# A change to a kernel

A Trainium2 kernel in Tile for eight cores. Each change is traced through the code before it is run; then its result is given, and at the end why.

## The inputs

From the reference program:

~~~python
kernel_name = 'mk_adj_ffn_d1_adj_r2_2548f5'
_drawn_inputs = setup_float32
def setup_float32(seed: int=0):
    np.random.seed(seed)
    _w = jnp.asarray
    def _rec_inputs():
        import jax
        import jax.numpy as jnp
        _gk = jax.random.key(0)
        x = -0.0002928 + 1 * jax.random.normal(jax.random.fold_in(_gk, 1), (8192, 128), jnp.float32)
        _w = (1.0 + jnp.arange(8192, dtype=jnp.float32)) ** (-0.5)
        _w = _w / _w.mean()
        _pij = jnp.clip(0.000488281 * _w[:, None] * _w[None, :], 0.0, 1.0)
        _a = jax.random.uniform(jax.random.fold_in(_gk, 2), (8192, 8192)) < _pij
        _a = jnp.logical_or(_a, jnp.eye(8192, dtype=bool))
        _af = _a.astype(jnp.float32)
        _af = _af * jax.random.uniform(jax.random.fold_in(_gk, 3), (8192, 8192), jnp.float32, 0.05, 6.10351e-05)
        adj = _af
        return (x, adj)
    x, adj = _rec_inputs()
    def _L0_gnn_setup():
        import jax, jax.numpy as jnp
        import numpy as np
        N_NODES = 8192
        D_FEAT = 128
        key = jax.random.key(0)
        k1, k2, k3, k4 = jax.random.split(key, 4)
        X = jax.random.normal(k1, (N_NODES, D_FEAT), dtype=jnp.float32)
        A_hat = jax.random.uniform(k2, (N_NODES, N_NODES), dtype=jnp.float32) / N_NODES
        w = jax.random.uniform(k3, (N_NODES,), dtype=jnp.float32)
        W_agg = jax.random.normal(k4, (D_FEAT, D_FEAT), dtype=jnp.float32) / np.sqrt(D_FEAT)
        return {'X': X, 'A_hat': A_hat, 'w': w, 'W_agg': W_agg}
    _L0_gnn_all = _L0_gnn_setup()
    _L0_gnn_in = {k: v for k, v in _L0_gnn_all.items() if k in ('w', 'W_agg')}
    del _L0_gnn_all
    def _L0_ffn_setup():
        import jax, jax.numpy as jnp
        import numpy as np
        C = 128
        HID = 512
        E = 8
        TEMP = 1.0
        key = jax.random.key(0)
        ks = jax.random.split(key, 7)
        x = jax.random.normal(ks[0], (8, 8192, C), dtype=jnp.float32)
        W1 = jax.random.normal(ks[1], (C, HID), dtype=jnp.float32) * 0.02
        b1 = jnp.zeros((HID,), dtype=jnp.float32)
        Wg = jax.random.normal(ks[2], (HID, E), dtype=jnp.float32) * 0.02
        bg = jnp.zeros((E,), dtype=jnp.float32)
        Wd = jax.random.normal(ks[3], (E, HID, C), dtype=jnp.float32) * 0.02
        bd = jnp.zeros((E, C), dtype=jnp.float32)
        return {'x': x, 'W1': W1, 'b1': b1, 'Wg': Wg, 'bg': bg, 'Wd': Wd, 'bd': bd}
    _L0_ffn_all = _L0_ffn_setup()
    _L0_ffn_in = {k: v for k, v in _L0_ffn_all.items() if k in ('W1', 'b1', 'Wg', 'bg', 'Wd', 'bd')}
    del _L0_ffn_all
    return {'x': x, 'adj': adj, 'L0_gnn_w': _L0_gnn_in['w'], 'L0_gnn_W_agg': _L0_gnn_in['W_agg'], 'L0_ffn_W1': _L0_ffn_in['W1'], 'L0_ffn_b1': _L0_ffn_in['b1'], 'L0_ffn_Wg': _L0_ffn_in['Wg'], 'L0_ffn_bg': _L0_ffn_in['bg'], 'L0_ffn_Wd': _L0_ffn_in['Wd'], 'L0_ffn_bd': _L0_ffn_in['bd']}
def setup_float32(seed=0):
    import zlib
    import numpy as np
    out = dict(_drawn_inputs(seed))
    spreads = {'L0_ffn_b1': (0.0, 0.8), 'L0_ffn_bg': (0.0, 0.594), 'L0_ffn_bd': (0.0, 0.8)}
    factors = {'L0_ffn_W1': 6.929, 'L0_ffn_Wg': 6.729, 'L0_ffn_Wd': 8.0}
    for name, (base, spread) in spreads.items():
        noise = np.random.default_rng([zlib.crc32(name.encode()), seed]).standard_normal(out[name].shape)
        drawn = base * np.exp(spread * noise) if base else spread * noise
        out[name] = jnp.asarray(drawn.astype(out[name].dtype))
    for name, factor in factors.items():
        out[name] = (out[name] * factor).astype(out[name].dtype)
    return out
def setup_inputs():
    return {k: jnp.asarray(v).astype(jnp.bfloat16) for k, v in setup_float32(0).items()}
~~~

## The kernel

This version passes the check below. Parts that the changes do not touch are left out, as marked.

~~~python
import numpy as np
import concourse.bass as bass
import concourse.tile as tile
from concourse import mybir
from concourse.libnrt import (
    PhysicalAddress,
    get_dma_mask_from_physical,
    logical_to_physical_core_id,
)
F32 = mybir.dt.float32
BF16 = mybir.dt.bfloat16
F16 = mybir.dt.float16
I32 = mybir.dt.int32
U32 = mybir.dt.uint32
ACTF = mybir.ActivationFunctionType
ALU = mybir.AluOpType
AX = mybir.AxisListType
N = 8192
D = 128
HID = 512
E = 8
ROWS = N // 8
NT = ROWS // 128
# ... lines 24 to 31 stand in the diff
        "L0_gnn_w": (("core_a", "core_b", "hbm"),),
    }
def kernel(tc, ins, outs):
    nc = tc.nc
    x, adj = ins["x"], ins["adj"]
    out = outs[0]
    ET = mybir.EngineType
    ident_dram = nc.inline_tensor(np.eye(128, dtype=np.float32), name="ident_c")
    iota_dram = nc.inline_tensor(
        np.tile(np.arange(8, dtype=np.float32), (128, 1)), name="iota_c"
    )
    from contextlib import ExitStack
# ... lines 44 to 53 stand in the diff
        ps_m = ep(tc.psum_pool(name="ps_m", bufs=2))
        ep(tc.manual_schedule(engines={ET.PE, ET.Activation, ET.DVE, ET.SP, ET.Pool}))
        pid_a = nc.scalar.partition_id()
        pid_s = nc.sync.partition_id()
        pid_g = nc.gpsimd.partition_id()
        xq = x.rearrange("(q r) d -> q r d", q=4)
        xo = const.tile([128, NS, D], BF16, name="xo")
        for q in range(4):
            eng, pid = ((nc.scalar, pid_a), (nc.sync, pid_s))[q % 2]
            eng.dma_start(
                out=xo[32 * q : 32 * q + 32].rearrange("p (c e) d -> p c (e d)", e=2),
                in_=xq[q, bass.ds(pid * (32 * NS) + 32 * LOC, 32 * NS), :].rearrange(
                    "(c j e) d -> j c (e d)", j=32, e=2
                ),
            )
        ident = const.tile([128, 128], F32, name="ident")
        nc.scalar.dma_start(out=ident[:], in_=ident_dram[:])
        xs = const.tile([128, 64, D], BF16, name="xs")
        def load_xs(t0, n):
            for q in range(4):
                nc.sync.dma_start(
                    out=xs[32 * q : 32 * q + 32, t0 : t0 + n, :].rearrange(
                        "p (c e) d -> p c (e d)", e=2
                    ),
                    in_=xq[q, 32 * t0 : 32 * (t0 + n), :].rearrange(
                        "(c j e) d -> j c (e d)", j=32, e=2
                    ),
                )
        a_tiles = []
        def load_a(ci, f0):
            t0, nt, F = CHUNKS[ci]
            a = apool.tile([128, 4096], BF16, name="a")
            for q in range(4):
                nc.sync.dma_start(
                    out=a[32 * q : 32 * q + 32, 0 : nt * 4 * F].rearrange(
                        "p (g f) -> p g f", f=F
                    ),
                    in_=adj[
                        t0 * 128 : (t0 + nt) * 128,
                        q * 2048 + f0 : q * 2048 + f0 + F,
                    ].rearrange("(i g) f -> i g f", i=32),
                )
            a_tiles.append(a)
        PIECES = [
            (ci, f0) for ci in range(len(CHUNKS)) for f0 in range(0, 2048, CHUNKS[ci][2])
        ]
        xr = const.tile([128, NT, D], BF16, name="xr")
        gw = const.tile([128, NT], BF16, name="gw")
        wagg = const.tile([128, D], BF16, name="wagg")
        w1 = const.tile([128, HID], BF16, name="w1")
        b1 = const.tile([128, 4], BF16, name="b1")
        wg = const.tile([128, 4, E], BF16, name="wg")
        bg = const.tile([128, E], BF16, name="bg")
# ... lines 107 to 119 stand in the diff
        nc.vector.memset(warm[:], 0.0)
        one = const.tile([128, 1], F32, name="one")
        nc.vector.memset(one[:], 1.0)
        nc.scalar.activation(one[:], one[:], ACTF.Sqrt)
        pool_loads = [
            (xr[:, t0 : t0 + nt, :].rearrange("p t d -> p (t d)"),
             x[bass.ds(pid_g * ROWS + t0 * 128, nt * 128), :].rearrange(
                 "(p t) d -> p (t d)", t=nt))
            for t0, nt, _ in CHUNKS
        ] + [
            (gw[:, t0 : t0 + nt],
             ins["L0_gnn_w"][t0 * 128 : (t0 + nt) * 128].rearrange("(p t) -> p t", t=nt))
            for t0, nt, _ in CHUNKS
        ]
        for o_, i_ in pool_loads:
            nc.gpsimd.dma_start(out=o_, in_=i_)
        def load_weights():
            nc.gpsimd.dma_start(out=wagg[:], in_=ins["L0_gnn_W_agg"][:, :])
            nc.gpsimd.dma_start(out=w1[:], in_=ins["L0_ffn_W1"][:, :])
            nc.gpsimd.dma_start(
                out=b1[:], in_=ins["L0_ffn_b1"][:].rearrange("(p h) -> p h", h=4)
            )
            nc.gpsimd.dma_start(
                out=wg[:], in_=ins["L0_ffn_Wg"][:, :].rearrange("(p h) e -> p h e", h=4)
            )
            nc.gpsimd.dma_start(
                out=bg[:], in_=ins["L0_ffn_bg"][:].unsqueeze(0).broadcast_to([128, E])
            )
            nc.gpsimd.dma_start(out=bd[:], in_=ins["L0_ffn_bd"][:, :])
            nc.gpsimd.dma_start(out=iota8[:], in_=iota_dram[:])
        def rstd(dst, var, n):
# ... lines 151 to 167 stand in the diff
        mv_o = const.tile([128, NS, 2], F32, name="mv_o")
        bs_l = const.tile([128, LOC, 6], F32, name="bs_l")
        mv_l = const.tile([128, LOC, 2], F32, name="mv_l")
        def bn(src, bs, lo, hi):
            for t in range(lo, hi):
                nc.vector.bn_stats(bs[:, t, :], src[:, t, :])
        def aggr(bs, mv, lo, hi):
            for t in range(lo, hi):
                nc.vector.bn_aggr(mv[:, t, :], bs[:, t, :])
        def root(mv, st, lo, hi):
            nc.vector.tensor_scalar(st[:, lo:hi], mv[:, lo:hi, 1], EPS, None, ALU.add)
            nc.scalar.activation(st[:, lo:hi], st[:, lo:hi], ACTF.Sqrt)
        def finish(mv, st, n, lo, hi):
            nc.vector.reciprocal(st[:, lo:hi], st[:, lo:hi])
            nc.vector.scalar_tensor_tensor(
                st[:, n + lo : n + hi], mv[:, lo:hi, 0], -1.0, st[:, lo:hi],
                ALU.mult, ALU.mult,
            )
        bn(xo, bs_o, 0, NS)
        aggr(bs_o, mv_o, 0, NS)
        root(mv_o, st_own, 0, NS)
        bn(xs, bs_l, 0, 3)
        finish(mv_o, st_own, NS, 0, NS)
        pst = ps_m.tile([128, 128], F32, name="pst", tag="m")
        nc.tensor.transpose(pst[0 : 2 * NS, :], st_own[:], ident[:])
        st_snd = const.tile([2 * NS, 128], F32, name="st_snd")
        bn(xs, bs_l, 3, 6)
        nc.vector.tensor_copy(st_snd[:], pst[0 : 2 * NS, :])
# ... lines 196 to 226 stand in the diff
        xn = const.tile([128, 64, D], F16, name="xn")
        st_all = const.tile([128, 8, 2 * NS], F32, name="st_all")
        def normalise(t):
            if t < LOC:
                rr, nb = st_loc[:, t : t + 1], st_loc[:, LOC + t : LOC + t + 1]
            else:
                r, k = (t - LOC) // NS, (t - LOC) % NS
                rr, nb = st_all[:, r, k : k + 1], st_all[:, r, NS + k : NS + k + 1]
            if t % 2 == 0:
                nc.scalar.activation(
                    xn[:, t, :], xs[:, t, :], ACTF.Identity, bias=nb, scale=rr
                )
            else:
                nc.gpsimd.tensor_scalar(
                    xn[:, t, :], xs[:, t, :], rr, nb, ALU.mult, ALU.add
                )
        st_rcv = const.tile([2 * NS, 8, 128], F32, name="st_rcv")
        with tc.collective(replica_groups=GROUPS, shared_outs=[st_rcv[:]], sems=1) as cc:
            (rs,) = cc.sems
            inc = cc.remote_dma_broadcast_einops(
                st_rcv[:], st_snd[:], remote_sem=rs, repeat="R p f -> S p R f"
# ... lines 248 to 265 stand in the diff
        th = const.tile([128, NT], F32, name="th")
        sg = const.tile([128, NT], F32, name="sg")
        oms = const.tile([128, NT], F32, name="oms")
# ... lines 269 to 523 stand in the diff
            for arm in tc.SwitchCoreId([ET.Pool]):
                lg_ = arm.logical
                rank = lg_ % 8
                phys = [
                    logical_to_physical_core_id(
                        lg_ - rank + r, arm.node_id_4 & 1, trn_type="TRN2"
                    )
                    for r in range(8)
                ]
                masks = [get_dma_mask_from_physical(phys[r], phys[0]) for r in range(8)]
                total = sum(m.bit_count() for m in masks[1:])
                outv = out.rearrange("(r n) d -> r n d", r=8)
                def store(t0, nt, lo, hi, src):
                    nc.gpsimd.dma_start(
                        out=outv[lo:hi, t0 * 128 : (t0 + nt) * 128, :].rearrange(
                            "r (p t) d -> p r (t d)", t=nt
                        ),
                        in_=src.rearrange("p r t d -> p r (t d)"),
                    )
                if rank == 0:
                    cc.wait_entry_barrier(synchronizes=[land[:]])
                    for (s0, sn), ls in zip(SENDS, cc.sems):
                        mine = [c for c in CHUNKS if s0 <= c[0] < s0 + sn]
                        for t0, nt, _ in mine:
                            store(t0, nt, 0, 1, osb[:, t0 : t0 + nt, :].unsqueeze(1))
                        cc.wait_inc(ls, total, acquire=[land[:, :, s0 : s0 + sn, :]])
                        for t0, nt, _ in mine:
                            store(t0, nt, 1, 8, land[:, 1:8, t0 : t0 + nt, :])
                else:
                    pa0 = PhysicalAddress.from_phys(phys[0])
                    for (s0, sn), ls in zip(SENDS, cc.sems):
                        cc.remote_dma(
                            land[:, rank, s0 : s0 + sn, :],
                            osb[:, s0 : s0 + sn, :],
# ... lines 558 to 562 left out
~~~

## The check

Each version is built for the chip and then run in the instruction-level simulator with its race detector on. The run must end, and the outputs must be finite and agree with the reference within bounds. A version can fail by a data race, a semaphore race, a deadlock, NaN or inf, wrong values, a read of memory that it has not written, or a refusal by the build. The simulator fills memory that was never written with NaN and refuses most reads of bytes that still belong to an earlier tile. Tile gives a tile its slot at its first write; tiles of one tag take their slots in the order in which the code first writes them, while other ready work may be reordered; a deadlock over slots is found when the kernel is built. The race detector takes semaphore waits and drains, with what follows from them, as order. Queue order serves between TensorE's matmuls and transposes, except in the row-tile case below; on another engine it does not order a compute instruction's write after an earlier compute instruction's read, whatever the distance. It also counts as data races, when nothing orders them, two engines on one PSUM bank and 32-partition quadrant, reads included; two matmuls from different row tiles of one tiling mode into one bank and quadrant; and two Pool instructions in which different Q7 cores both read or both write the same 16 partitions, the cores being counted from each operand's start partition. A wait on an engine's compute instruction covers its earlier compute instructions. Most reads of SBUF or PSUM bytes last written under another tensor's name are refused, padding included.

## Change 1, to the kernel above

~~~diff
--- before.py
+++ after.py
@@ -24,8 +24,66 @@
 EPS = 1e-5
 GROUPS = [list(range(8))]
 LOC = 16
+MAXR = 256
+APOOL, ATPOOL = 6, 5
 NS = (64 - LOC) // 8
-CHUNKS = [(0, 3, 256), (3, 2, 512), (5, 2, 512), (7, 1, 512)]
+CHUNKS = [(0, 2, 512), (2, 2, 512), (4, 2, 512), (6, 1, 512), (7, 1, 512)]
+class Plan:
+    HOP = 0.17
+    def __init__(self, free, slots):
+        self.ops, self.free, self.slots = [], dict(free), dict(slots)
+    def add(self, eng, dur, prio, emit, deps=(), acq=(), rel=(), after=0.0, lat=0.0):
+        op = dict(eng=eng, dur=dur, prio=(prio, len(self.ops)), emit=emit, acq=acq,
+                  rel=rel, deps=[d for d in deps if d is not None], after=after, lat=lat,
+                  start=None)
+        self.ops.append(op)
+        return op
+    def run(self):
+        todo, slots, rels, free = list(self.ops), dict(self.slots), [], dict(self.free)
+        now, order = 0.0, []
+        while todo:
+            for t, p in [r for r in rels if r[0] <= now + 1e-9]:
+                slots[p] += 1
+            rels = [r for r in rels if r[0] > now + 1e-9]
+            nxt = [r[0] for r in rels]
+            busy = set()
+            for op in sorted(todo, key=lambda o: o["prio"]):
+                if op["eng"] in busy:
+                    continue
+                if any(d["start"] is None for d in op["deps"]):
+                    if op["eng"] == "SP":
+                        busy.add("SP")
+                    continue
+                ready = max(
+                    [op["after"], free[op["eng"]]]
+                    + [d["start"] + d["dur"] + d["lat"] + (self.HOP if d["eng"] != op["eng"] else 0.06)
+                       for d in op["deps"]]
+                )
+                if ready > now + 1e-9:
+                    nxt.append(ready)
+                    if op["eng"] == "SP":
+                        busy.add("SP")
+                    continue
+                if any(slots[p] <= 0 for p in op["acq"]):
+                    if op["eng"] == "SP":
+                        busy.add("SP")
+                    continue
+                for p in op["acq"]:
+                    slots[p] -= 1
+                op["start"] = now
+                free[op["eng"]] = now + op["dur"]
+                for p in op["rel"]:
+                    rels.append((now + op["dur"] + self.HOP, p))
+                    nxt.append(now + op["dur"] + self.HOP)
+                nxt.append(now + op["dur"])
+                busy.add(op["eng"])
+                order.append(op)
+                todo.remove(op)
+            if todo:
+                nxt = [t for t in nxt if t > now + 1e-9]
+                assert nxt, "the plan cannot run"
+                now = min(nxt)
+        return order
 def input_shard_spec():
     return {
         "adj": (("core_a", "core_b", "hbm"), None),
@@ -44,10 +102,11 @@
     with ExitStack() as es:
         ep = es.enter_context
         const = ep(tc.sbuf_pool(name="const", bufs=1))
-        apool = ep(tc.sbuf_pool(name="apool", bufs=6))
-        atpool = ep(tc.sbuf_pool(name="atpool", bufs=5))
+        apool = ep(tc.sbuf_pool(name="apool", bufs=APOOL))
+        atpool = ep(tc.sbuf_pool(name="atpool", bufs=ATPOOL))
         wk = ep(tc.sbuf_pool(name="wk", bufs=2))
         sm = ep(tc.sbuf_pool(name="sm", bufs=3))
+        zp = ep(tc.sbuf_pool(name="zp", bufs=3))
         ps_y = ep(tc.psum_pool(name="ps_y", bufs=2))
         ps_e = ep(tc.psum_pool(name="ps_e", bufs=2))
         ps_h = ep(tc.psum_pool(name="ps_h", bufs=2))
@@ -107,13 +166,6 @@
         bd = const.tile([E, D], BF16, name="bd")
         wd = const.tile([128, E, 4, D], BF16, name="wd")
         iota8 = const.tile([128, 8], F32, name="iota8")
-        load_xs(0, LOC)
-        load_a(*PIECES[0])
-        load_a(*PIECES[1])
-        load_xs(LOC, 16)
-        load_a(*PIECES[2])
-        load_a(*PIECES[3])
-        load_xs(LOC + 16, 48 - LOC)
         mhalf = const.tile([128, 8], F32, name="mhalf")
         nc.gpsimd.memset(mhalf[:], -0.5)
         warm = const.tile([128, 512], BF16, name="warm")
@@ -151,17 +203,6 @@
             ve = sm.tile([128, 8], F32, name="ve")
             nc.gpsimd.tensor_scalar(ve[:, 0:n], var, EPS, None, ALU.add)
             nc.gpsimd.tensor_tensor(dst, ve[:, 0:n], mhalf[:, 0:n], ALU.pow)
-        def stats8(src, st):
-            bs = sm.tile([128, 8, 6], F32, name="bs")
-            mv = sm.tile([128, 8, 2], F32, name="mv")
-            for t in range(8):
-                nc.vector.bn_stats(bs[:, t, :], src[:, t, :])
-            for t in range(8):
-                nc.vector.bn_aggr(mv[:, t, :], bs[:, t, :])
-            rstd(st[:, 0:8], mv[:, :, 1], 8)
-            nc.vector.scalar_tensor_tensor(
-                st[:, 8:16], mv[:, :, 0], -1.0, st[:, 0:8], ALU.mult, ALU.mult
-            )
         st_own = const.tile([128, 2 * NS], F32, name="st_own")
         st_loc = const.tile([128, 2 * LOC], F32, name="st_loc")
         bs_o = const.tile([128, NS, 6], F32, name="bs_o")
@@ -196,31 +237,24 @@
         bn(xs, bs_l, 6, 8)
         aggr(bs_l, mv_l, 0, 8)
         root(mv_l, st_loc, 0, 8)
-        bn(xs, bs_l, 8, 10)
         finish(mv_l, st_loc, LOC, 0, 8)
-        bn(xs, bs_l, 10, LOC)
-        aggr(bs_l, mv_l, 8, LOC)
-        root(mv_l, st_loc, 8, LOC)
         identb = const.tile([128, 128], F16, name="identb")
         at_tiles = {}
-        def transpose_a(i):
+        def transpose_a(i, part, parts):
             ci, f0 = PIECES[i]
             t0, nt, F = CHUNKS[ci]
-            a = a_tiles[i]
             n = nt * 4 * F
-            at = atpool.tile([128, 4096], BF16, name="at")
-            nc.vector.transpose(
-                at[:, 0:n].bitcast(I32).rearrange(
-                    "p (c b i) -> p b c i", c=F // 64, b=nt * 4
-                ),
-                a[:, 0:n].bitcast(I32).rearrange(
-                    "p (b c i) -> p b c i", b=nt * 4, c=F // 64
-                ),
-            )
-            at_tiles[i] = at
-        transpose_a(0)
-        finish(mv_l, st_loc, LOC, 8, LOC)
-        transpose_a(1)
+            if part == 0:
+                at_tiles[i] = atpool.tile([128, 4096], BF16, name="at")
+            c = F // 64 // parts
+            src = a_tiles[i][:, 0:n].bitcast(I32).rearrange(
+                "p (b c i) -> p b c i", b=nt * 4, c=F // 64
+            )
+            dst = at_tiles[i][:, 0:n].bitcast(I32).rearrange(
+                "p (c b i) -> p b c i", c=F // 64, b=nt * 4
+            )
+            cs = slice(part * c, part * c + c)
+            nc.vector.transpose(dst[:, :, cs, :], src[:, :, cs, :])
         pw = ps_y.tile([128, 512], F32, name="pw", tag="py")
         for i in range(12):
             nc.tensor.matmul(pw[:], warm[:, 0:128], warm[:], start=True, stop=True)
@@ -248,18 +282,7 @@
             )
             cc.wait_inc(rs, inc, acquire=[st_rcv[:]])
         load_weights()
-        for t in range(LOC):
-            normalise(t)
         nc.scalar.activation(identb[:], ident[:], ACTF.Copy)
-        def gathered():
-            pst2 = ps_m.tile([128, 8, 2 * NS], F32, name="pst2", tag="m")
-            for r in range(8):
-                nc.tensor.transpose(
-                    pst2[:, r, :], st_rcv[:, r, :], ident[0 : 2 * NS, 0 : 2 * NS]
-                )
-            nc.vector.tensor_copy(st_all[:], pst2[:])
-            for t in range(LOC, 64):
-                normalise(t)
         w1p = const.tile([128, 4, 128], BF16, name="w1p")
         b1f = const.tile([128, 4], F32, name="b1f")
         st_r = const.tile([128, 16], F32, name="st_r")
@@ -269,255 +292,367 @@
         al = const.tile([128, NT], F32, name="al")
         be = const.tile([128, NT], F32, name="be")
         base = const.tile([128, NT, D], F32, name="base")
-        def prep1():
-            stats8(xr, st_r)
-            nc.scalar.activation(th[:], gw[:], ACTF.Tanh, scale=0.5)
+        osb = const.tile([128, NT, D], BF16, name="osb")
+        plan = Plan(
+            dict(SP=0.0, DMA=0.0, V=10.6, A=10.6, P=12.0, G=13.0),
+            dict(a=APOOL, at=ATPOOL, py=2, ph=2, pe=2, m=2, z=3),
+        )
+        add = plan.add
+        piece_ld, xs_ld = [], {}
+        def add_xs(t0, n, prio):
+            op = add("SP", n * 0.0993, prio, lambda: load_xs(t0, n), lat=2.0, after=2.5)
+            for t in range(t0, t0 + n):
+                xs_ld[t] = op
+        def add_piece(i):
+            ci, f0 = PIECES[i]
+            _, nt, F = CHUNKS[ci]
+            piece_ld.append(
+                add("SP", max(2.25, nt * F * 0.0031), i, lambda: load_a(ci, f0),
+                    acq=["a"], lat=2.0)
+            )
+        add_xs(0, LOC, -1)
+        xs_at = {0: (LOC, 24), 2: (32, 16), 3: (48, 16)}
+        for i in range(len(PIECES)):
+            add_piece(i)
+            if i in xs_at:
+                add_xs(*xs_at[i], i)
+            if i == 4:
+                wd_ld = add(
+                    "SP", 3.2, i,
+                    lambda: nc.sync.dma_start(
+                        out=wd[:],
+                        in_=ins["L0_ffn_Wd"][:, :, :].rearrange(
+                            "e (p h) d -> p e h d", h=4
+                        ),
+                    ),
+                    lat=2.0,
+                )
+        def gather_pe():
+            pst2 = ps_m.tile([128, 8, 2 * NS], F32, name="pst2", tag="m")
+            for r in range(8):
+                nc.tensor.transpose(
+                    pst2[:, r, :], st_rcv[:, r, :], ident[0 : 2 * NS, 0 : 2 * NS]
+                )
+            hold["pst2"] = pst2
+        hold = {}
+        g1 = add("P", 0.5, -3, gather_pe, acq=["m"], after=15.0)
+        g2 = add(
+            "V", 0.2, -3, lambda: nc.vector.tensor_copy(st_all[:], hold["pst2"][:]),
+            [g1], rel=["m"],
+        )
+        def loc2():
+            bn(xs, bs_l, 8, LOC)
+            aggr(bs_l, mv_l, 8, LOC)
+            nc.vector.tensor_scalar(
+                st_loc[:, 8:LOC], mv_l[:, 8:LOC, 1], EPS, None, ALU.add
+            )
+        l1 = add("V", 2.6, -3, loc2)
+        l2 = add("A", 0.1, -3, lambda: nc.scalar.activation(
+            st_loc[:, 8:LOC], st_loc[:, 8:LOC], ACTF.Sqrt), [l1])
+        l3 = add("V", 0.3, -3, lambda: finish(mv_l, st_loc, LOC, 8, LOC), [l2])
+        xn_op = {}
+        for t in range(64):
+            xn_op[t] = add(
+                "AG"[t % 2], (0.387, 0.421)[t % 2], -2 + t / 64,
+                lambda t=t: normalise(t),
+                [xs_ld[t], g2 if t >= LOC else l3 if t >= 8 else None], after=10.6,
+            )
+        bs_r = const.tile([128, NT, 6], F32, name="bs_r")
+        mv_r = const.tile([128, NT, 2], F32, name="mv_r")
+        pr = [
+            add("V", 0.404, 0.5 + j / 8, lambda j=j: bn(xr, bs_r, 2 * j, 2 * j + 2))
+            for j in range(4)
+        ]
+        pr.append(add("V", 0.85, 0.9, lambda: (
+            aggr(bs_r, mv_r, 0, NT),
+            nc.vector.tensor_scalar(st_r[:, 0:8], mv_r[:, :, 1], EPS, None, ALU.add),
+        ), pr))
+        pr_a = add("A", 0.1, -2, lambda: nc.scalar.activation(
+            st_r[:, 0:8], st_r[:, 0:8], ACTF.Sqrt), [pr[-1]])
+        pr_v = add("V", 0.3, 0.5, lambda: finish(mv_r, st_r, 8, 0, 8), [pr_a])
+        pr_t = add("A", 1.4, 0.4, lambda: nc.scalar.activation(
+            th[:], gw[:], ACTF.Tanh, scale=0.5), [pr_a, xn_op[62]])
+        def coeffs():
+            nc.gpsimd.tensor_scalar(sg[:], th[:], 0.5, 0.5, ALU.mult, ALU.add)
+            nc.gpsimd.tensor_scalar(oms[:], th[:], -0.5, 0.5, ALU.mult, ALU.add)
+            nc.gpsimd.tensor_mul(al[:], oms[:], st_r[:, 0:8])
+            nc.gpsimd.tensor_scalar(al[:], al[:], 1.0, None, ALU.add)
+            nc.gpsimd.tensor_mul(be[:], oms[:], st_r[:, 8:16])
+        pr_c = add("G", 1.2, 0.4, coeffs, [pr_t, pr_v])
+        def base_t(t):
+            nc.gpsimd.tensor_scalar(
+                base[:, t, :], xr[:, t, :], al[:, t : t + 1], be[:, t : t + 1],
+                ALU.mult, ALU.add,
+            )
+        base_op = [
+            add("G", 0.43, 0.45 + t * 0.5, lambda t=t: base_t(t), [pr_c])
+            for t in range(NT)
+        ]
+        def weights_pool():
             nc.gpsimd.tensor_copy(w1p[:], w1[:].rearrange("c (p h) -> c h p", h=4))
             nc.gpsimd.tensor_copy(b1f[:], b1[:])
-        def prep2():
-            nc.vector.tensor_scalar(sg[:], th[:], 0.5, 0.5, ALU.mult, ALU.add)
-            nc.vector.tensor_scalar(oms[:], th[:], -0.5, 0.5, ALU.mult, ALU.add)
-            nc.vector.tensor_mul(al[:], oms[:], st_r[:, 0:8])
-            nc.vector.tensor_scalar(al[:], al[:], 1.0, None, ALU.add)
-            nc.vector.tensor_mul(be[:], oms[:], st_r[:, 8:16])
-            for t in range(NT):
-                nc.gpsimd.tensor_scalar(
-                    base[:, t, :], xr[:, t, :], al[:, t : t + 1], be[:, t : t + 1],
-                    ALU.mult, ALU.add,
-                )
-        osb = const.tile([128, NT, D], BF16, name="osb")
-        def ffn_stages(ci, py):
+        w_op = add("G", 0.8, 0.3, weights_pool, [xn_op[63]])
+        def add_ffn(ci, py, last, prev2):
             t0, nt, F = CHUNKS[ci]
             R = nt * 128
+            pr0 = 100 * ci + 50
             st = {}
-            def s_yt():
-                yt = wk.tile([128, 384], BF16, name="yt")
+            def yt_():
+                yt = wk.tile([128, MAXR], BF16, name="yt")
                 nc.scalar.activation(
                     yt[:, 0:R].rearrange("p (t i b) -> p b t i", t=nt, b=4),
-                    py[:, 0:R].rearrange("p (b t i) -> p b t i", t=nt, b=4),
+                    py["t"][:, 0:R].rearrange("p (b t i) -> p b t i", t=nt, b=4),
                     ACTF.Copy,
                 )
                 st["yt"] = yt
-            def s_agg():
-                pa = ps_m.tile([128, 384], F32, name="pa", tag="m")
-                t1 = wk.tile([128, 384], F32, name="t1")
+            o_yt = add("A", 0.05 + 0.107 * nt, pr0, yt_, [last, prev2], rel=["py"])
+            def agg_():
+                st["pa"] = pa = ps_m.tile([128, MAXR], F32, name="pa", tag="m")
                 for k in range(nt):
                     sl = slice(128 * k, 128 * k + 128)
                     nc.tensor.matmul(
                         pa[:, sl], st["yt"][:, sl], wagg[:], start=True, stop=True
                     )
+            o_agg = add("P", 0.13 * nt, pr0, agg_, [o_yt], acq=["m"])
+            def relu_():
+                st["t1"] = t1 = wk.tile([128, MAXR], F32, name="t1")
                 for k in range(nt):
                     sl = slice(128 * k, 128 * k + 128)
                     nc.scalar.activation(
-                        t1[:, sl], pa[:, sl], ACTF.Relu, scale=sg[:, t0 + k : t0 + k + 1]
-                    )
-                x1 = wk.tile([128, 384], F32, name="x1")
+                        t1[:, sl], st["pa"][:, sl], ACTF.Relu,
+                        scale=sg[:, t0 + k : t0 + k + 1],
+                    )
+            o_relu = add("A", 0.251 * nt, pr0, relu_, [o_agg, pr_c], rel=["m"])
+            def x1_():
+                st["x1"] = x1 = wk.tile([128, MAXR], F32, name="x1")
                 nc.vector.tensor_add(
-                    x1[:, 0:R], t1[:, 0:R],
+                    x1[:, 0:R], st["t1"][:, 0:R],
                     base[:, t0 : t0 + nt, :].rearrange("p t d -> p (t d)"),
                 )
-                bs = sm.tile([128, 8, 6], F32, name="bs")
-                mv = sm.tile([128, 8, 2], F32, name="mv")
+                bs = sm.tile([128, 2, 6], F32, name="bs")
+                st["mv"] = mv = sm.tile([128, 2, 2], F32, name="mv")
                 for k in range(nt):
                     nc.vector.bn_stats(bs[:, k, :], x1[:, 128 * k : 128 * k + 128])
                 for k in range(nt):
                     nc.vector.bn_aggr(mv[:, k, :], bs[:, k, :])
-                r2 = sm.tile([128, 4], F32, name="r2")
-                rstd(r2[:, 0:nt], mv[:, 0:nt, 1], nt)
-                st.update(x1=x1, mv=mv, r2=r2)
-            def s_xt():
-                xn2 = wk.tile([128, 384], F16, name="xn2")
-                pt = ps_m.tile([128, 384], F16, name="pt", tag="m")
+            o_x1 = add("V", 0.32 + 0.41 * nt, pr0, x1_,
+                       [o_relu] + base_op[t0 : t0 + nt])
+            def pow_():
+                st["r2"] = r2 = sm.tile([128, 4], F32, name="r2")
+                rstd(r2[:, 0:nt], st["mv"][:, 0:nt, 1], nt)
+            o_pow = add("G", 0.63 + 0.16 * nt, pr0 - 60, pow_, [o_x1])
+            def xn2_():
+                st["xn2"] = xn2 = wk.tile([128, MAXR], F16, name="xn2")
                 for k in range(nt):
                     sl = slice(128 * k, 128 * k + 128)
                     nc.vector.tensor_scalar(
                         xn2[:, sl], st["x1"][:, sl], st["mv"][:, k, 0:1],
                         st["r2"][:, k : k + 1], ALU.subtract, ALU.mult,
                     )
+            o_xn2 = add("V", 0.256 * nt, pr0, xn2_, [o_pow])
+            def tr_():
+                st["pt"] = pt = ps_m.tile([128, MAXR], F16, name="pt", tag="m")
                 for k in range(nt):
                     sl = slice(128 * k, 128 * k + 128)
-                    nc.tensor.transpose(pt[:, sl], xn2[:, sl], identb[:])
-                xT = wk.tile([128, 384], F16, name="xT")
-                nc.vector.tensor_copy(xT[:, 0:R], pt[:, 0:R])
-                st["xT"] = xT
-            def s_w1():
-                hs = wk.tile([128, 4, 384], F16, name="hs")
-                g = 512 // R
-                for h0 in range(0, 4, g):
-                    n = min(g, 4 - h0)
-                    ph = ps_h.tile([128, 512], F32, name="ph")
-                    for j in range(n):
+                    nc.tensor.transpose(pt[:, sl], st["xn2"][:, sl], identb[:])
+            o_tr = add("P", 0.13 * nt, pr0, tr_, [o_xn2], acq=["m"])
+            def xT_():
+                st["xT"] = xT = wk.tile([128, MAXR], F16, name="xT")
+                nc.scalar.activation(xT[:, 0:R], st["pt"][:, 0:R], ACTF.Copy)
+            o_xT = add("A", 0.05 + 0.107 * nt, pr0, xT_, [o_tr], rel=["m"])
+            g = 512 // R
+            gelus = []
+            for h0 in range(0, 4, g):
+                def w1_(h0=h0):
+                    st["ph", h0] = ph = ps_h.tile([128, 512], F32, name="ph")
+                    for j in range(g):
                         nc.tensor.matmul(
                             ph[:, R * j : R * j + R], w1p[:, h0 + j, :],
                             st["xT"][:, 0:R], start=True, stop=True,
                         )
-                    for j in range(n):
+                def gelu_(h0=h0):
+                    if h0 == 0:
+                        st["hs"] = wk.tile([128, 4, MAXR], F16, name="hs")
+                    for j in range(g):
                         nc.scalar.activation(
-                            hs[:, h0 + j, 0:R], ph[:, R * j : R * j + R], ACTF.Gelu,
+                            st["hs"][:, h0 + j, 0:R],
+                            st["ph", h0][:, R * j : R * j + R], ACTF.Gelu,
                             bias=b1f[:, h0 + j : h0 + j + 1],
                         )
-                st["hs"] = hs
-            def s_gate():
-                hs = st["hs"]
-                pg = ps_m.tile([128, 3, E], F32, name="pg", tag="m")
+                o_w1 = add("P", 0.3, pr0, w1_, [o_xT, w_op], acq=["ph"])
+                gelus.append(
+                    add("A", g * (0.144 + 0.107 * nt), pr0, gelu_, [o_w1], rel=["ph"])
+                )
+            def gate_():
+                st["pg"] = pg = ps_m.tile([128, 2, E], F32, name="pg", tag="m")
                 for k in range(nt):
                     for h in range(4):
                         nc.tensor.matmul(
-                            pg[:, k, :], hs[:, h, 128 * k : 128 * k + 128], wg[:, h, :],
-                            start=h == 0, stop=h == 3,
+                            pg[:, k, :], st["hs"][:, h, 128 * k : 128 * k + 128],
+                            wg[:, h, :], start=h == 0, stop=h == 3,
                         )
-                lg = sm.tile([128, 3, E], F32, name="lg")
+            o_gate = add("P", 0.27 * nt, pr0, gate_, gelus, acq=["m"])
+            def lg_():
+                st["lg"] = lg = sm.tile([128, 2, E], F32, name="lg")
                 nc.vector.tensor_add(
-                    lg[:, 0:nt, :], pg[:, 0:nt, :],
+                    lg[:, 0:nt, :], st["pg"][:, 0:nt, :],
                     bg[:].unsqueeze(1).broadcast_to([128, nt, E]),
                 )
-                mx = sm.tile([128, 3, 8], F32, name="mx")
-                ix = sm.tile([128, 3, 8], U32, name="ix")
+                st["mx"] = mx = sm.tile([128, 2, 8], F32, name="mx")
+                st["ix"] = ix = sm.tile([128, 2, 8], U32, name="ix")
                 for k in range(nt):
                     nc.vector.max(mx[:, k, :], lg[:, k, :])
-                ld = sm.tile([128, 3, E], F32, name="ld")
+                st["ld"] = ld = sm.tile([128, 2, E], F32, name="ld")
                 nc.vector.tensor_sub(
                     ld[:, 0:nt, :], lg[:, 0:nt, :],
                     mx[:, 0:nt, 0:1].broadcast_to([128, nt, E]),
                 )
-                et = sm.tile([128, 3, E], F32, name="et")
-                nc.scalar.activation(et[:, 0:nt], ld[:, 0:nt], ACTF.Tanh, scale=0.5)
                 for k in range(nt):
                     nc.vector.max_index(ix[:, k, :], mx[:, k, :], lg[:, k, :])
-                ixf = sm.tile([128, 3, 1], F32, name="ixf")
-                nc.vector.tensor_copy(ixf[:, 0:nt], ix[:, 0:nt, 0:1])
-                oh = sm.tile([128, 3, E], F32, name="oh")
+            o_lg = add("V", 0.42 + 0.16 * nt, pr0, lg_, [o_gate], rel=["m"])
+            def tanh_():
+                st["et"] = et = sm.tile([128, 2, E], F32, name="et")
+                nc.scalar.activation(
+                    et[:, 0:nt], st["ld"][:, 0:nt], ACTF.Tanh, scale=0.5
+                )
+            o_tanh = add("A", 0.11, pr0, tanh_, [o_lg])
+            def oh_():
+                ixf = sm.tile([128, 2, 1], F32, name="ixf")
+                nc.vector.tensor_copy(ixf[:, 0:nt], st["ix"][:, 0:nt, 0:1])
+                st["oh"] = oh = sm.tile([128, 2, E], F32, name="oh")
                 nc.vector.tensor_tensor(
                     oh[:, 0:nt], iota8[:].unsqueeze(1).broadcast_to([128, nt, E]),
                     ixf[:, 0:nt].broadcast_to([128, nt, E]), ALU.is_equal,
                 )
-                dn = sm.tile([128, 3, E], F32, name="dn")
+            o_oh = add("V", 0.3, pr0, oh_, [o_lg])
+            def sel_():
+                et = st["et"]
+                dn = sm.tile([128, 2, E], F32, name="dn")
                 nc.vector.tensor_scalar(
                     dn[:, 0:nt], et[:, 0:nt], -1.0, 1.0, ALU.mult, ALU.add
                 )
                 nc.vector.reciprocal(dn[:, 0:nt], dn[:, 0:nt])
-                ex = sm.tile([128, 3, E], F32, name="ex")
+                ex = sm.tile([128, 2, E], F32, name="ex")
                 nc.vector.scalar_tensor_tensor(
                     ex[:, 0:nt], et[:, 0:nt], 1.0, dn[:, 0:nt], ALU.add, ALU.mult
                 )
-                sme = sm.tile([128, 3, 1], F32, name="sme")
+                sme = sm.tile([128, 2, 1], F32, name="sme")
                 nc.vector.reduce_sum(sme[:, 0:nt], ex[:, 0:nt], axis=AX.X)
                 nc.vector.reciprocal(sme[:, 0:nt], sme[:, 0:nt])
-                m = sm.tile([128, 3, E], F32, name="m")
+                st["m"] = m = sm.tile([128, 2, E], F32, name="m")
                 nc.vector.tensor_mul(
-                    m[:, 0:nt], oh[:, 0:nt], sme[:, 0:nt].broadcast_to([128, nt, E])
-                )
-                mb = sm.tile([128, 3, E], F16, name="mb")
-                nc.vector.tensor_copy(mb[:, 0:nt], m[:, 0:nt])
-                st["m"], st["mb"] = m, mb
-            def s_bd():
-                pm = ps_m.tile([128, 384], F16, name="pm", tag="m")
+                    m[:, 0:nt], st["oh"][:, 0:nt],
+                    sme[:, 0:nt].broadcast_to([128, nt, E]),
+                )
+            o_sel = add("V", 1.25, pr0, sel_, [o_tanh, o_oh])
+            def mb_():
+                st["mb"] = mb = sm.tile([128, 2, E], F16, name="mb")
+                nc.gpsimd.tensor_copy(mb[:, 0:nt], st["m"][:, 0:nt])
+            o_mb = add("G", 0.2, pr0 - 60, mb_, [o_sel])
+            def pm_():
+                st["pm"] = pm = ps_m.tile([128, MAXR], F16, name="pm", tag="m")
                 for k in range(nt):
                     nc.tensor.transpose(
                         pm[0:E, 128 * k : 128 * k + 128], st["mb"][:, k, :], identb[:]
                     )
-                mT = sm.tile([E, 384], F16, name="mT")
-                nc.scalar.activation(mT[:, 0:R], pm[0:E, 0:R], ACTF.Copy)
-                pb = ps_m.tile([128, 384], F32, name="pb", tag="m")
+            o_pm = add("P", 0.13 * nt, pr0, pm_, [o_mb], acq=["m"])
+            def mT_():
+                st["mT"] = mT = sm.tile([E, MAXR], F16, name="mT")
+                nc.scalar.activation(mT[:, 0:R], st["pm"][0:E, 0:R], ACTF.Copy)
+            o_mT = add("A", 0.05 + 0.107 * nt, pr0, mT_, [o_pm], rel=["m"])
+            def pb_():
+                st["pb"] = pb = ps_m.tile([128, MAXR], F32, name="pb", tag="m")
                 for k in range(nt):
                     sl = slice(128 * k, 128 * k + 128)
-                    nc.tensor.matmul(pb[:, sl], mT[:, sl], bd[:], start=True, stop=True)
-                x1b = wk.tile([128, 384], F32, name="x1b")
-                nc.vector.tensor_add(x1b[:, 0:R], st["x1"][:, 0:R], pb[:, 0:R])
-                st["x1b"] = x1b
-            def s_down(k, half):
-                pe = ps_e.tile([128, 4, D], F32, name="pe")
-                for h in range(4):
                     nc.tensor.matmul(
-                        pe[:], st["hs"][:, h, 128 * k : 128 * k + 128],
-                        wd[:, 4 * half : 4 * half + 4, h, :],
-                        start=h == 0, stop=h == 3,
-                    )
-                st["pe", k, half] = pe
-            def s_evac(k, half):
-                if half == 0:
-                    st["z", k] = wk.tile([128, E, D], BF16, name="z")
-                z = st["z", k]
-                pe = st["pe", k, half]
-                for j in range(4):
-                    e = 4 * half + j
-                    nc.scalar.activation(
-                        z[:, e, :], pe[:, j, :], ACTF.Copy, scale=st["m"][:, k, e : e + 1]
-                    )
-            def s_sum(k):
-                z = st["z", k]
-                nc.vector.tensor_add(z[:, 0:4, :], z[:, 0:4, :], z[:, 4:8, :])
-                nc.vector.tensor_add(z[:, 0:2, :], z[:, 0:2, :], z[:, 2:4, :])
-                nc.vector.tensor_add(z[:, 0, :], z[:, 0, :], z[:, 1, :])
-                nc.vector.tensor_add(
-                    osb[:, t0 + k, :], st["x1b"][:, 128 * k : 128 * k + 128], z[:, 0, :]
-                )
-            halves = [(k, h) for k in range(nt) for h in range(2)]
-            stages = [[s_agg], [], [s_xt], [s_w1], [s_gate, lambda: s_down(0, 0)]]
-            for j in range(1, len(halves) + 1):
-                fs = []
-                if j < len(halves):
-                    fs.append(lambda j=j: s_down(*halves[j]))
-                if j == 2:
-                    fs.append(s_bd)
-                fs.append(lambda j=j: s_evac(*halves[j - 1]))
-                if halves[j - 1][1] == 1:
-                    fs.append(lambda j=j: s_sum(halves[j - 1][0]))
-                stages.append(fs)
-            return s_yt, stages
-        LOOK = 2
-        n_loaded = 4
-        pending = []
+                        pb[:, sl], st["mT"][:, sl], bd[:], start=True, stop=True
+                    )
+            o_pb = add("P", 0.13 * nt, pr0, pb_, [o_mT], acq=["m"])
+            def x1b_():
+                st["x1b"] = x1b = wk.tile([128, MAXR], F32, name="x1b")
+                nc.vector.tensor_add(x1b[:, 0:R], st["x1"][:, 0:R], st["pb"][:, 0:R])
+            o_x1b = add("V", 0.07 + 0.133 * nt, pr0, x1b_, [o_pb], rel=["m"])
+            for k in range(nt):
+                ev = []
+                for half in range(2):
+                    def down_(k=k, half=half):
+                        st["pe", k, half] = pe = ps_e.tile([128, 4, D], F32, name="pe")
+                        for h in range(4):
+                            nc.tensor.matmul(
+                                pe[:], st["hs"][:, h, 128 * k : 128 * k + 128],
+                                wd[:, 4 * half : 4 * half + 4, h, :],
+                                start=h == 0, stop=h == 3,
+                            )
+                    def evac_(k=k, half=half):
+                        if half == 0:
+                            st["z", k] = zp.tile([128, E, D], BF16, name="z")
+                        for j in range(4):
+                            e = 4 * half + j
+                            nc.scalar.activation(
+                                st["z", k][:, e, :], st["pe", k, half][:, j, :],
+                                ACTF.Copy, scale=st["m"][:, k, e : e + 1],
+                            )
+                    o_d = add("P", 1.07, pr0, down_, gelus + [wd_ld], acq=["pe"])
+                    ev.append(
+                        add("A", 1.0, pr0, evac_, [o_d, o_sel],
+                            acq=["z"] if half == 0 else [], rel=["pe"])
+                    )
+                def sum_(k=k):
+                    z = st["z", k]
+                    nc.vector.tensor_add(z[:, 0:4, :], z[:, 0:4, :], z[:, 4:8, :])
+                    nc.vector.tensor_add(z[:, 0:2, :], z[:, 0:2, :], z[:, 2:4, :])
+                    nc.vector.tensor_add(z[:, 0, :], z[:, 0, :], z[:, 1, :])
+                    nc.vector.tensor_add(
+                        osb[:, t0 + k, :], st["x1b"][:, 128 * k : 128 * k + 128],
+                        z[:, 0, :],
+                    )
+                o_sum = add("V", 1.25, pr0, sum_, ev + [o_x1b], rel=["z"])
+            return o_sum
         i_piece = 0
+        done = [None, None]
         for ci, (t0, nt, F) in enumerate(CHUNKS):
             R = nt * 128
-            tp = F // 32
-            py = ps_y.tile([128, 512], F32, name="py")
+            py = {}
+            last = None
             for f0 in range(0, 2048, F):
-                while n_loaded < min(len(PIECES), i_piece + 6):
-                    load_a(*PIECES[n_loaded])
-                    n_loaded += 1
-                    if n_loaded == 8:
-                        nc.sync.dma_start(
-                            out=wd[:],
-                            in_=ins["L0_ffn_Wd"][:, :, :].rearrange(
-                                "e (p h) d -> p e h d", h=4
-                            ),
+                i = i_piece
+                parts = max(1, nt * F // 512)
+                n8 = F // 256
+                tr = []
+                for part in range(parts):
+                    tr.append(
+                        add("V", 0.07 + nt * F * 2 / parts / 960, 100 * ci + i,
+                            lambda i=i, part=part, parts=parts: transpose_a(i, part, parts),
+                            [piece_ld[i]] + tr[-1:],
+                            acq=["at"] if part == 0 else [],
+                            rel=["a"] if part == parts - 1 else [])
+                    )
+                for u in range(n8):
+                    def mm(i=i, u=u, f0=f0, F=F, R=R, py=py):
+                        if f0 == 0 and u == 0:
+                            py["t"] = ps_y.tile([128, 512], F32, name="py")
+                        atv = at_tiles[i][:, 0 : R // 32 * F].rearrange(
+                            "p (c n e) -> p c e n", c=F // 64, e=2
                         )
-                for j in range(i_piece, min(len(PIECES), i_piece + LOOK + 1)):
-                    if j not in at_tiles:
-                        transpose_a(j)
-                atv = at_tiles[i_piece][:, 0 : nt * 4 * F].rearrange(
-                    "p (c n e) -> p c e n", c=F // 64, e=2
-                )
-                for u in range(tp // 8):
-                    for v in range(8):
-                        t = f0 // 32 + u * 8 + v
-                        w = u * 8 + v
-                        nc.tensor.matmul(
-                            py[:, 0:R], xn[:, t, :], atv[:, w // 2, w % 2, :],
-                            start=t == 0, stop=t == 63,
-                        )
-                    slot = (f0 // 32) // 8 + u
-                    if ci == 0 and slot == 0:
-                        gathered()
-                    if ci == 0 and slot == 4:
-                        prep1()
-                    if ci == 0 and slot == 6:
-                        prep2()
-                    if pending:
-                        n = -(-len(pending) // (8 - slot)) if slot >= 4 else 1
-                        for _ in range(n):
-                            for f in pending.pop(0):
-                                f()
+                        for w in range(u * 8, u * 8 + 8):
+                            t = f0 // 32 + w
+                            nc.tensor.matmul(
+                                py["t"][:, 0:R], xn[:, t, :], atv[:, w // 2, w % 2, :],
+                                start=t == 0, stop=t == 63,
+                            )
+                    tt = range(f0 // 32 + u * 8, f0 // 32 + u * 8 + 8)
+                    last = add(
+                        "P", 8 * (R * 0.000513 + 0.002), 100 * ci + i, mm,
+                        [last, tr[(u + 1) * parts // n8 - 1]] + [xn_op[t] for t in tt],
+                        acq=["py"] if f0 == 0 and u == 0 else [],
+                        rel=["at"] if u == n8 - 1 else [],
+                    )
                 i_piece += 1
-            s_yt, pending = ffn_stages(ci, py)
-            s_yt()
-        for fs in pending:
-            for f in fs:
-                f()
+            done.append(add_ffn(ci, py, last, done[-2]))
+        for op in plan.run():
+            op["emit"]()
         land = const.tile([128, 8, NT, D], BF16, name="land")
-        SENDS = [(0, 5), (5, 2), (7, 1)]
+        SENDS = [(0, 4), (4, 2), (6, 1), (7, 1)]
         with tc.collective(
             replica_groups=GROUPS, shared_outs=[land[:]], sems=len(SENDS)
         ) as cc:
~~~

### Trace

1. Hunks in order.
   - Constants: `MAXR`, `APOOL`, `ATPOOL`, five `CHUNKS` (20 pieces, all F=512), and class `Plan`, a list scheduler in Python.
   - Pools: `apool`/`atpool` keep 6 and 5 slots; new SBUF pool `zp` with 3.
   - Preload block removed: `load_xs(0, LOC)`, four `load_a` calls and two more `load_xs` calls, touching `xs` and tag `a`.
   - `stats8` removed.
   - Statistics preamble: the parts over tiles 8 to 15 of `xs` are removed. `transpose_a` gets parts (tag `at`), and its two early calls go.
   - After the collective: the `normalise` loop and `gathered` are removed.
   - Main body: every load, transpose, matmul and FFN stage becomes a `plan.add`, emitted by `for op in plan.run(): op["emit"]()`. Tags `m`, `py`, `ph`, `pe`, `z`, `a`, `at`.
   - `SENDS` becomes four entries, so four semaphores.

2. Piece geometry. For nt=2, n = 2*4*512 = 4096, the whole `a` tile; for nt=1, 2048. `parts` is 2 or 1 and `n8` is 2. With two parts, c = 8//2 = 4, so part 0 writes column groups 0..3. Matmul u=0 uses w = 0..7, hence `w // 2` = 0..3, and waits on tr[(0+1)*2//2-1] = tr[0]. u=1 uses groups 4..7 and waits on tr[1]. With one part, u=0 gives index 1//2-1 = -1, which is tr[0] as well. The transposed bytes are complete for each matmul; this closes.

3. Slots. Is the emission order serially possible? `run` takes a slot only when `slots[p] > 0`, and a slot is returned only after the releasing op has started, so that op was appended to `order` earlier. Tags `a`, `at`, `py`, `ph`, `pe`, `m` and `z` thus never have more live tiles than slots in program order. The wk tiles are bounded otherwise: `[last, prev2]` with `done[-2]` gives None for ci=0 and ci=1 and chunk 0's last sum for ci=2, so two chunks at most are live against `bufs=2`; the sm pool has three. No cycle over slots shows.

4. FFN shapes. R=256 gives g=2 and h0 = 0, 2; R=128 gives g=4 and h0 = 0. `ph` is filled with g*R = 512 fp32 values, one 2 KiB bank, which the Trainium skill's page on PSUM allows for one matmul output region. `pe` is 4*128 = 512 fp32, also one bank. `pg` is two groups of 8 columns run one after the other: the second group's start clears written bits, but by then the first group has finished, so its data stays. In the plan GpSimd gets `mb_`, `pow_`, `coeffs`, `base_t`, `weights_pool` and the odd tiles' `normalise`, all with SBUF operands; none touches PSUM.

5. Sends. (0,4) covers chunks starting at 0 and 2, (4,2) the chunk at 4, then 6 and 7. Each chunk falls in exactly one send, and `zip(SENDS, cc.sems)` has four of each. Closes.

6. Where are the loads of `xs` now? Every `load_xs` call is inside `lambda: load_xs(t0, n)` in `add_xs`. The calls are `add_xs(0, LOC, -1)` and `xs_at = {0: (LOC, 24), 2: (32, 16), 3: (48, 16)}`. The ranges are 0..15, 16..39, 32..47 and 48..63. Tiles 32..39 are loaded twice. Does that harm values? In `load_xs` the row 32*t0 + 64c + 2j + e (in quarter q) goes to partition j and tile t0 + 2c + e; with t0 even in all calls the mapping is the same, so the second load writes the same bytes. `xs_ld[t]` ends as the later op for 32..39, so `normalise` is emitted after the second load. The overlap is wasteful only.

7. When are those lambdas run? Only in `plan.run()`, which stands after all `add_ffn` calls, near the end of the kernel. `add` itself only appends to `self.ops`. The position in the code therefore matters for readers of `xs` outside the plan.

8. Readers of `xs` outside the plan. The unchanged preamble still issues, directly:
   - `bn(xs, bs_l, 0, 3)` after `root(mv_o, st_own, 0, NS)`;
   - `bn(xs, bs_l, 3, 6)` before the copy to `st_snd`;
   - `bn(xs, bs_l, 6, 8)`, followed by `aggr(bs_l, mv_l, 0, 8)`, `root(mv_l, st_loc, 0, 8)` and `finish(mv_l, st_loc, LOC, 0, 8)`.
   
   Each `bn` calls `nc.vector.bn_stats(bs[:, t, :], src[:, t, :])` at once. In the passing code `load_xs(0, LOC)` came just after `iota8`, earlier than all of these. The diff deletes that line and no other immediate write of `xs` is left.

9. Could another printed line write `xs` first? The lines between its `const.tile` and the first `bn` on it are the definitions of `load_xs` and `load_a` (not calls), the lists `a_tiles` and `PIECES`, tile declarations, memsets, the `one` activation, the Pool loads of `xr` and `gw`, the weight-loading function, `rstd`, the helpers `bn`, `aggr`, `root` and `finish`, and the calls of the first three of these helpers for `xo`. The `xo` DMAs write another tensor. All line ranges omitted up to here stand in the diff, so no unseen line supplies the load.

10. Could the dependency tracking turn the order round? Dependencies follow the traced order: the first `bn_stats` on `xs[:, 0, :]` is traced before the DMA into it, so the DMA becomes a later write that must wait for the read, not its producer. The plan's times (`V=10.6`, the load starting at `after=2.5`) only sort ops within the plan; they do not move the preamble. The plan entry `l1`, for tiles 8..15, is emitted after the load, since the SP op starts at 2.5 and V opens at 10.6. So tiles 0..7 alone are hit.

11. Consequence. `xs` is a tile whose first access is a read of never-written memory, when by the slot rule it does not even hold a slot. If it got through, the bytes would be NaN fill, feeding `mv_l`, `st_loc` columns 0..7, then `xn[:, 0..7, :]` and all aggregates. The refused read comes ahead of any NaN in an output. It does not depend on timing.

12. Other early readers. `a_tiles[i]` is read only by `transpose_a`, which depends on `piece_ld[i]`; SP ops run strictly in order because a blocked one marks SP busy, so list indices match. `wd` is read by `down_`, which has `wd_ld`. `w1p` is read after `w_op`. `st_all` is written by `g2` before `normalise(t)` for t >= 16. `identb` is written before the plan runs. These close.

13. Weighing. Geometry, slots, sends and the doubled load hold. The certain fault, met first on every schedule, is the preamble's `bn(xs, bs_l, 0, 3)` before any DMA into `xs`. The version is expected to fail as a read of unwritten memory; an allocator complaint at build or a NaN report is the less likely form of the same fault.

Verdict before the run: it reads memory that it has not written, or goes out of bounds (chance of passing: 3 in 100).

### Result

The version read memory that it had not written, or went out of bounds.

~~~text
concourse.bass_interp.WorkerFailure: Worker process crashed during simulation: 1 (exit code 1), 2 (exit code 1), 3 (exit code 1), 4 (exit code 1), 5 (exit code 1), 6 (exit code 1), 7 (exit code 1), 8 (exit code 1)
Worker 1 raised RuntimeError: Attempt to read data for sbuf tensor xs_139 (id: 8) accessed memory that's uninitialized
(The other workers' errors are in this exception's `raised`, and on stderr.)
~~~

## Trying a fix

Steps 8 and 10 already found it: `xs_139` in the message is `xs`, and all eight workers refuse its uninitialised bytes. A repair must issue `load_xs(0, LOC)` before `bn(xs, bs_l, 0, 3)`; its plan entry should then only keep the modelled time.

~~~diff
--- before.py
+++ after.py
@@ -167,4 +167,5 @@
         wd = const.tile([128, E, 4, D], BF16, name="wd")
         iota8 = const.tile([128, 8], F32, name="iota8")
+        load_xs(0, LOC)
         mhalf = const.tile([128, 8], F32, name="mhalf")
         nc.gpsimd.memset(mhalf[:], -0.5)
@@ -311,5 +312,7 @@
                     acq=["a"], lat=2.0)
             )
-        add_xs(0, LOC, -1)
+        xs_first = add("SP", LOC * 0.0993, -1, lambda: None, lat=2.0, after=2.5)
+        for t in range(LOC):
+            xs_ld[t] = xs_first
         xs_at = {0: (LOC, 24), 2: (32, 16), 3: (48, 16)}
         for i in range(len(PIECES)):
~~~

The DMA into tiles 0 to 15 now precedes every `bn` on them, so each read gets a producer. The empty SP entry keeps the plan's order and slot counts, and no tile or byte of space is added. A second fault in the never-reached simulated body, such as a race or wrong values, could still show; slots, transposed groups and the row mapping recount cleanly, so that risk is modest. Chance of passing: 86 in 100.

The patched version passed the check.

The run confirms that the direct `load_xs(0, LOC)` supplies the reads and that the rest passes; the patched version was not run on a chip. The patch cures the fault and keeps the planned schedule, giving up only the deferral of this one load. The cause's "all eight workers refuse" goes too far: eight crashed, but only Worker 1's error is printed. The doubled load of tiles 32 to 39 remains, harmless to values.

## Why change 1 failed

The deciding rule comes from the code's order and the message: a read needs a write issued before it, and an entry in the plan issues nothing until `op["emit"]()` runs. Before the change, the direct `load_xs(0, LOC)` just after `iota8` protected the preamble's reads.

A chip would be harmed as well: by the code, tiles 0 to 7 would be normalised with statistics of whatever SBUF held (not run).

The trace in hindsight. Steps 8 to 10 decided it, and they hold.

The message settles step 13's doubt: a refused read came, not a build complaint or NaN.

To carry over. When direct loads are moved into deferred closures of a scheduler, list every reader of the loaded tile, whether issued directly or itself deferred, and check that a load is issued before it.
